# A change to a kernel

A Trainium2 kernel in Tile for eight cores. Each change is traced through the code before it is run; then its result is given, and at the end why.

## The inputs

From the reference program:

~~~python
kernel_name = 'mk_xattn_seq_d1_seqx_r4_2f29ba'
~~~

The reference program's inputs, by name, type and shape, before any split over the cores:

~~~text
x: bfloat16 [8, 256, 512]
ctx_2048: bfloat16 [8, 256, 512]
L0_xattn_ln1_w: bfloat16 [512]
L0_xattn_ln1_b: bfloat16 [512]
L0_xattn_ln2_w: bfloat16 [512]
L0_xattn_ln2_b: bfloat16 [512]
L0_xattn_maa_x: bfloat16 [512]
L0_xattn_maa_w1: bfloat16 [512, 160]
L0_xattn_maa_w2: bfloat16 [5, 32, 512]
L0_xattn_maa_stack: bfloat16 [5, 512]
L0_xattn_time_decay: bfloat16 [512]
L0_xattn_decay_w1: bfloat16 [512, 64]
L0_xattn_decay_w2: bfloat16 [64, 512]
L0_xattn_faaaa: bfloat16 [32, 16]
L0_xattn_Wr: bfloat16 [512, 512]
L0_xattn_Wk: bfloat16 [512, 512]
L0_xattn_Wv: bfloat16 [512, 512]
L0_xattn_Wg: bfloat16 [512, 512]
L0_xattn_Wo: bfloat16 [512, 512]
L0_xattn_gn_w: bfloat16 [512]
L0_xattn_gn_b: bfloat16 [512]
L0_xattn_ffn_maa_k: bfloat16 [512]
L0_xattn_ffn_maa_r: bfloat16 [512]
L0_xattn_ffn_Wk: bfloat16 [512, 512]
L0_xattn_ffn_Wr: bfloat16 [512, 512]
L0_xattn_ffn_Wv: bfloat16 [512, 512]
~~~

## The kernel

This version passes the check below. Lines that stand in the diff are not repeated here, as marked.

~~~python
import concourse.bass as bass
from concourse import mybir
from concourse.libnrt import CoreAddress, get_dma_mask_from_physical, logical_to_physical_core_id
ACT = mybir.ActivationFunctionType
ALU = mybir.AluOpType
ET = mybir.EngineType
BF = mybir.dt.bfloat16
F32 = mybir.dt.float32
PRE = "L0_xattn_"
EPS = 1e-5
NWARM = 8
def input_shard_spec():
    return {
        "x": (("core_a", "core_b", "hbm"), None, None),
        "ctx_2048": (("core_a", "core_b", "hbm"), None, None),
    }
def kernel(tc, ins, outs):
    nc = tc.nc
    g = {k[len(PRE):]: v for k, v in ins.items() if k.startswith(PRE)}
    x_d, ctx_d, out = ins["x"], ins["ctx_2048"], outs[0]
# ... lines 21 to 28 stand in the diff
        def big(name):
            return pa.tile([128, 1024], F32, name=name, tag="A")
        def bank(name, shape=(128, 512), dt=F32):
            return pt.tile(list(shape), dt, name=name, tag="T")
        fl = lambda t: t[:].rearrange("p h j t -> p (h j t)")
        q128 = lambda ap: ap.rearrange("(a p) -> a p", p=128)
        def hj(name, dt=BF):
            return tile([128, 2, 4, 128], dt, name)
        def jh(ap):
            return ap.rearrange("p (j h t) -> p h j t", j=4, h=2)
        with tc.manual_schedule(engines={ET.PE, ET.Activation, ET.DVE, ET.Pool, ET.SP}):
            eps = tile([128, 1], F32, "eps")
            dum = tile([128, 1], F32, "dum")
            V.memset(eps[:], EPS)
            S.activation(dum[:], eps[:], ACT.Abs_reciprocal_sqrt)
            x_sb = tile([128, 2, 512], BF, "x_sb")
            xv = x_d[0].rearrange("(h p) e -> p h e", h=2)
            rows1 = tile([40, 128], BF, "rows1")
            rows2 = tile([28, 128], BF, "rows2")
            for h in range(2):
                Y.dma_start(out=x_sb[:, h, :], in_=xv[:, h, :])
            Y.dma_start(out=rows1[0:4, :], in_=q128(g["ln1_w"][:]))
            Y.dma_start(out=rows1[4:8, :], in_=q128(g["ln1_b"][:]))
            Y.dma_start(out=rows1[8:16, :], in_=ctx_d[0, 0:2, :].rearrange("r (a p) -> (r a) p", p=128))
            Y.dma_start(out=rows1[16:20, :], in_=q128(g["maa_x"][:]))
            Y.dma_start(out=rows1[20:40, :], in_=g["maa_stack"][:, :].rearrange("i (a p) -> (i a) p", p=128))
            w1 = tile([128, 4, 160], BF, "w1")
            Y.dma_start(out=w1[:], in_=g["maa_w1"][:, :].rearrange("(a p) f -> p a f", p=128))
            wvn = tile([128, 4, 512], BF, "wvn")
# ... lines 58 to 64 stand in the diff
            Y.dma_start(out=dw1[:], in_=g["decay_w1"][:, :].rearrange("(a p) f -> p a f", p=128))
            Y.dma_start(out=dw2[0:64, :], in_=g["decay_w2"][:, :])
            Y.dma_start(out=dw2[64:65, :], in_=g["time_decay"][:].unsqueeze(0))
            WT = {}
            def load_t(n):
                WT[n] = tile([128, 4, 512], BF, "wt_" + n)
                Y.dma_start_transpose(out=WT[n][:], in_=g[n][:, :])
            load_t("Wk")
# ... lines 73 to 79 stand in the diff
                Y.dma_start(out=rows2[4 * n:4 * n + 4, :], in_=src)
            load_t("Wo")
            load_t("Wg")
            load_t("ffn_Wk")
            load_t("ffn_Wr")
            load_t("ffn_Wv")
            ident = tile([128, 128], BF, "ident")
            b1 = tile([128, 128], BF, "b1")
            ones = tile([128, 512], BF, "ones")
            V.memset(ones[:], 1.0)
            G.memset(ident[:], 0.0)
            G.affine_select(out=ident[:], in_=ident[:], compare_op=ALU.not_equal, fill=1.0, base=0,
                            pattern=[[-1, 128]], channel_multiplier=1)
            def hot(ap, n):
                for _ in range(n):
                    T.matmul(ap, lhsT=ones[:, 0:128], rhs=ones[:], start=True, stop=True, skip_group_check=True)
            def warm(n, w=512):
                wu = bank("wu")
                for _ in range(n):
                    T.matmul(wu[:, 0:w], lhsT=ones[:, 0:128], rhs=ones[:, 0:w], start=True, stop=True, skip_group_check=True)
            warm(NWARM)
            G.memset(b1[:], 1.0)
            bv = b1[:].rearrange("p (h d) -> p h d", d=16)
            G.affine_select(out=bv, in_=bv, compare_op=ALU.is_ge, fill=0.0, base=0,
                            pattern=[[-16, 8], [0, 16]], channel_multiplier=1)
            G.affine_select(out=bv, in_=bv, compare_op=ALU.is_ge, fill=0.0, base=15,
                            pattern=[[16, 8], [0, 16]], channel_multiplier=-1)
            b16 = tile([128, 128], BF, "b16")
            V.tensor_scalar(b16[:], b1[:], 1.0 / 16, None, ALU.mult)
            cmat = tile([128, 128], BF, "cmat")
            V.tensor_tensor(cmat[:], ident[:], b16[:], ALU.subtract)
            m4 = tile([128, 4], F32, "m4")
            lm_ = tile([128, 1], F32, "lm_")
            m8 = tile([128, 8], F32, "m8")
            V.reduce_sum(m8[:], ident[:].rearrange("p (i c) -> p c i", c=8), axis=mybir.AxisListType.X)
            V.reduce_sum(lm_[:], ident[:, 0:64], axis=mybir.AxisListType.X)
            V.reduce_sum(m4[:], b1[:, 0:128:16].rearrange("p (a v) -> p v a", v=4), axis=mybir.AxisListType.X)
            drep = tile([128, 4, 16, 16], F32, "drep")
            kbe = tile([128, 2, 512], BF, "kbe")
            kbo = tile([128, 2, 512], BF, "kbo")
            dh = tile([65, 256], BF, "dh")
            G.memset(drep[:, :, :, 0:1], 0.0)
            G.memset(kbe[:], 0.0)
            G.memset(kbo[:], 0.0)
            G.memset(dh[64:65, :], 1.0)
            cols1 = tile([128, 40], F32, "cols1")
            ln1w, ln1b, st0, st1 = (lambda j: cols1[:, j:j + 1]), (lambda j: cols1[:, 4 + j:5 + j]), cols1[:, 8:12], cols1[:, 12:16]
            mxc = lambda j: cols1[:, 16 + j:17 + j]
            st_1 = tile([128, 2, 6], F32, "st_1")
            mv_1 = tile([128, 2, 2], F32, "mv_1")
            sd_1 = tile([128, 2], F32, "sd_1")
# ... lines 131 to 146 stand in the diff
                    T.matmul(tp[:, 0:40], lhsT=rows1[:], rhs=ident[0:40, 0:40], start=True, stop=True)
            V.tensor_copy(cols1[:], tp[:, 0:40])
            S.activation(dum[:], sd_1[:, 1:2], ACT.Tanh)
            ext1 = tile([128, 4, 2, 136], BF, "ext1")
            V.tensor_copy(ext1[:, :, 0, 0:1], st1.unsqueeze(2))
            w1s = tile([128, 4, 160], BF, "w1s")
            for j in (0, 2, 1, 3):
                dst = ext1[:, j, :, 8:136].rearrange("p h (i c) -> p h c i", c=8)
                src = lnt[j // 2][:, j % 2, :, :].rearrange("p h (c i) -> p h c i", c=8)
                if j < 2:
# ... lines 157 to 163 stand in the diff
            V.tensor_copy(ext1[:, :, 1, 1:8], ext1[:, :, 1, 128:135])
# ... lines 165 to 188 stand in the diff
                for j in range(4):
                    T.matmul(pxr(ps, mm), lhsT=w1[:, j, c0:c0 + mm], rhs=xn[:, j], start=(j == 0), stop=False)
                for j in range(4):
                    T.matmul(pxr(ps, mm), lhsT=w1s[:, j, c0:c0 + mm], rhs=sx[:, j], start=False, stop=(j == 3))
            pre_lora(pxa, 0, 128)
# ... lines 194 to 214 stand in the diff
                V.tensor_tensor(lm[:], lm[:], xn, ALU.add)
            def proj(ps, src, w):
                for j in range(4):
                    for e in range(4):
                        T.matmul(ps[:, 256 * j:256 * j + 256], lhsT=w[:, e, 128 * j:128 * j + 128], rhs=src(e), start=(e == 0), stop=(e == 3))
            of_ = lambda t: (lambda e: t[:, e, :, :])
# ... lines 221 to 231 stand in the diff
            S.activation(dh[0:64, :], pd[:], ACT.Tanh)
            e1 = hj("e1", F32)
            kt, wt = hj("kt"), hj("wt")
            for j2 in range(2):
                pw = bank("pww%d" % j2)
                for j in range(2):
# ... lines 238 to 244 stand in the diff
            S.activation(kt[:], jh(pk[:]), ACT.Copy)
            ts = tile([128, 960], F32, "ts")
            wl = tile([128, 896], BF, "wl")
            src, off, n = fl(e1), 0, 512
# ... lines 249 to 259 stand in the diff
            T.matmul(tp[:, 0:28], lhsT=rows2[:, :], rhs=ident[0:28, 0:28], start=True, stop=True)
            cols2 = tile([128, 28], F32, "cols2")
            V.tensor_copy(cols2[:], tp[:, 0:28])
            uc = lambda j: cols2[:, j:j + 1]
            ln2w, ln2b = (lambda j: cols2[:, 12 + j:13 + j]), (lambda j: cols2[:, 16 + j:17 + j])
# ... lines 265 to 278 stand in the diff
                    T.matmul(pn[:, 512 * h:512 * h + 512], lhsT=lmv[:, e, h], rhs=wvc[:, e, :], start=(e == 0), stop=(e == 3))
            vz = tile([128, 8, 2, 512], BF, "vz")
            vn = tile([128, 2, 512], BF, "vn")
            def lr(t, l, s):
                return fl(t).rearrange("p (m s i c) -> p m s i c", s=2, i=l, c=8)[:, :, s, :, :]
            def wb(w, l, s):
                return w.rearrange("p (m s c) -> p m s c", s=2, c=8)[:, :, s, :].unsqueeze(2).to_broadcast([128, 64 // l, l, 8])
            kb, rf, rf16 = hj("kb"), hj("rf"), hj("rf16")
            f1 = lambda t, s: lr(t, 1, s).rearrange("p m i c -> p m (i c)")
            V.tensor_copy(f1(kb, 1), f1(kt, 1))
            V.tensor_tensor(f1(kb, 0), f1(kt, 0), f1(wt, 1), ALU.mult)
            V.tensor_tensor(lr(kb, 2, 0), lr(kb, 2, 0), wb(w2, 2, 1), ALU.mult)
            V.tensor_tensor(lr(kb, 4, 0), lr(kb, 4, 0), wb(w4, 4, 1), ALU.mult)
            def kb_transpose(lv):
                tpk = bank("tpk%d" % lv, (128, 2, 512), BF)
                for h in range(2):
                    for j in range(4):
                        T.transpose(tpk[:, h, 128 * j:128 * j + 128], kb[:, h, j, :], ident[:])
                return tpk
            k8n = tile([128, 2, 512], BF, "k8n")
# ... lines 299 to 306 stand in the diff
                S.activation(hv(dst[:])[:, :, s, :], hv(tpk[:])[:, :, s, :], ACT.Copy)
            pr_ps = big("pr")
            proj(pr_ps, of_(lmr), WT["Wr"])
# ... lines 310 to 333 stand in the diff
                V.tensor_tensor(lr(rf, 2, 1), lr(rf, 2, 1), wb(w2, 2, 0), ALU.mult)
                V.tensor_tensor(lr(rf, 4, 1), lr(rf, 4, 1), wb(w4, 4, 0), ALU.mult)
                V.tensor_tensor(lr(rf16, 8, 1), lr(rf, 8, 1), wb(w8, 8, 0), ALU.mult)
                sp2 = lambda t: t[:].rearrange("p h j (s t) -> p (h j) s t", s=2)[:, :, 0, :]
                V.tensor_copy(sp2(rf16), sp2(rf))
            v8 = lambda t: fl(t).rearrange("p (m n) -> p m n", n=64)
            chain = {1: v8(rt)}
            def band_a(d):
                n = 64 - 8 * d
                pr = tile([128, 16, n], BF, "pr%d" % d, tag="pr%d" % d)
                if d >= 2:
                    gd = tile([128, 16, 64], BF, "gd%d" % d, tag="gd%d" % (d % 3))
                    V.tensor_tensor(gd[:, :, 8 * d:64], chain[d - 1][:, :, 8 * d:64], v8(wt)[:, :, 8:64 - 8 * (d - 1)], ALU.mult)
                    chain[d] = gd[:]
                V.tensor_tensor(pr[:], (chain[d] if d else v8(rt))[:, :, 8 * d:64], v8(kt)[:, :, 0:n], ALU.mult)
                return pr
            def band_s(d, pr):
                n = 64 - 8 * d
                sbv = tile([128, 2, 8 * n], BF, "sbv%d" % d, tag="sbv%d" % d)
                if d >= 4:
                    ps = bank("sb%d" % d)
                    T.matmul(ps[:, 0:16 * n], lhsT=b1[:], rhs=pr[:], start=True, stop=True)
                    S.activation(sbv[:].rearrange("p b x -> p (b x)"), ps[:, 0:16 * n], ACT.Copy)
                    return sbv
                for b in range(2):
                    ps = bank("sb%d%d" % (d, b))
                    if d == 0:
                        for j in range(4):
                            T.matmul(ps[:, 128 * j:128 * j + 128], lhsT=ublk[:, j, :], rhs=pr[:, 8 * b + 2 * j:8 * b + 2 * j + 2, :], start=True, stop=True)
                    else:
                        T.matmul(ps[:, 0:8 * n], lhsT=b1[:], rhs=pr[:, 8 * b:8 * b + 8, :], start=True, stop=True)
                    S.activation(sbv[:, b, :], ps[:, 0:8 * n], ACT.Copy)
                return sbv
            def band_b(d, sbv):
                n = 64 - 8 * d
# ... lines 369 to 375 stand in the diff
                for j in range(4):
                    T.matmul(ps[:, j, :, 0:1], lhsT=ident[:], rhs=s0c[:, j, :].unsqueeze(2), start=True, stop=True)
                    for h in range(2):
                        nn = 8 - h
                        for s, kbx in ((0, kbe), (1, kbo)):
                            for q in range(4):
                                ch = 128 * j + 32 * q
                                T.matmul(ps[32 * q:32 * q + 32, j, :, 1 + 8 * h:1 + 8 * h + nn].rearrange("p d c -> p c d"),
# ... lines 384 to 391 stand in the diff
                for v in (2 * v2, 2 * v2 + 1):
                    pv = ps[:, 512 * (v % 2):512 * (v % 2) + 512].rearrange("p (j c d) -> p j c d", j=4, d=16)
                    for j in range(4):
                        for q in range(2):
# ... lines 396 to 433 stand in the diff
            a[3] = band_a(3)
            band_b(1, sv[1])
            r_decay()
            pg = big("pg")
            proj(pg, lambda e: lmg[:, e, :], WT["Wg"])
            sv[3] = band_s(3, a[3])
            band_b(2, sv[2])
            for d in (4, 5):
# ... lines 442 to 447 stand in the diff
            sv[5] = band_s(5, a[5])
            for d in (6, 7):
# ... lines 450 to 455 stand in the diff
            state8(1, 1)
            sv[6] = band_s(6, a[6])
            sv[7] = band_s(7, a[7])
            inter(s8, rf, 64, 0, range(8))
# ... lines 460 to 484 stand in the diff
                S.activation(sd[h][:].rearrange("p j t -> p (j t)"), pv2[h][:], ACT.Abs_reciprocal_sqrt, bias=eps[:, 0:1])
# ... lines 486 to 551 stand in the diff
            inter(s8, rf, 64, 1, range(8))
            gn_a(1)
# ... lines 554 to 571 stand in the diff
            ffn_k(0)
            ln2_b(1)
            ffn_kk(0)
            ffn_x(1, "k")
            ffn_x(1, "r")
            prr = big("prr")
            pf = big("pf")
            ffn_r(0)
            ffn_b1(0)
            ffn_k(1)
            ffn_kk(1)
            ffn_b2(0)
            ffn_r(1)
            ffn_b1(1)
            ffn_b2(1)
        with tc.collective(replica_groups=[list(range(8))], shared_outs=[every[0], every[1]], sems=2) as cc:
            for arm in tc.SwitchCoreId([ET.Pool, ET.SP], n=128):
                me_l = arm.logical
                rank = me_l % 8
                base = me_l - rank
                to0 = [get_dma_mask_from_physical(logical_to_physical_core_id(base + r, 0), logical_to_physical_core_id(base, 0)) for r in range(8)]
                if rank:
                    peer = CoreAddress.from_physical(logical_to_physical_core_id(base, 0))
                    for h in range(2):
                        cc.remote_dma(every[h][:, rank, :], mine[h][:], remote_sem=cc.sems[h], pid=peer.pnc, routing_id=peer.rid, dma_engine_mask=to0[rank])
                else:
                    cc.wait_entry_barrier(synchronizes=[])
                    for h in range(2):
                        o = out[:, 128 * h:128 * h + 128, :].rearrange("b p e -> p b e")
                        Y.dma_start(out=o[:, 0], in_=mine[h][:])
                        cc.wait_inc(cc.sems[h], sum(bin(m).count("1") for m in to0[1:]), acquire=[every[h]])
                        Y.dma_start(out=o[:, 1:8], in_=every[h][:, 1:8])
~~~

## The check

Each version is built for the chip and then run in the instruction-level simulator with its race detector on. The run must end, and the outputs must be finite and agree with the reference within bounds. A version can fail by a data race, a semaphore race, a deadlock, NaN or inf, wrong values, a read of memory that it has not written, or a refusal by the build. The simulator fills memory that was never written with NaN and refuses most reads of bytes that still belong to an earlier tile. Tile gives a tile its slot at its first write; tiles of one tag take their slots in the order in which the code first writes them, while other ready work may be reordered; a deadlock over slots is found when the kernel is built. The race detector takes semaphore waits and drains, with what follows from them, as order. Queue order serves between TensorE's matmuls and transposes, except in the row-tile case below; on another engine it does not order a compute instruction's write after an earlier compute instruction's read, whatever the distance. It also counts as data races, when nothing orders them, two engines on one PSUM bank and 32-partition quadrant, reads included; two matmuls from different row tiles of one tiling mode into one bank and quadrant; and two Pool instructions in which different Q7 cores both read or both write the same 16 partitions, the cores being counted from each operand's start partition. A wait on an engine's compute instruction covers its earlier compute instructions. Most reads of SBUF or PSUM bytes last written under another tensor's name are refused, padding included.

## Change 1, to the kernel above

~~~diff
--- before.py
+++ after.py
@@ -21,8 +21,8 @@
     V, S, G, T, Y = nc.vector, nc.scalar, nc.gpsimd, nc.tensor, nc.sync
     with (
         tc.sbuf_pool(name="sb", bufs=1) as sb,
-        tc.psum_pool(name="pa", bufs=3) as pa,
-        tc.psum_pool(name="pt", bufs=2) as pt,
+        tc.psum_pool(name="pa", bufs=2) as pa,
+        tc.psum_pool(name="pt", bufs=4) as pt,
     ):
         def tile(shape, dt, name, **kw):
             return sb.tile(shape, dt, name=name, **kw)
@@ -58,7 +58,6 @@
             Y.dma_start(out=wvn[:], in_=g["Wv"][:, :].rearrange("(a p) f -> p a f", p=128))
             m2a = tile([128, 512], BF, "m2a")
             m2b = tile([32, 512], BF, "m2b")
-            mstb = tile([1, 512], BF, "mstb")
             dw1 = tile([128, 4, 64], BF, "dw1")
             dw2 = tile([65, 512], BF, "dw2")
             Y.dma_start(out=m2a[:], in_=g["maa_w2"][0:4].rearrange("i k e -> (i k) e"))
@@ -73,7 +72,6 @@
             load_t("Wr")
             s0 = tile([128, 4, 16], BF, "s0")
             Y.dma_start(out=m2b[:], in_=g["maa_w2"][4])
-            Y.dma_start(out=mstb[:], in_=g["maa_stack"][4:5, :])
             Y.dma_start(out=s0[:], in_=ctx_d[0, 2:18, :].flatten().rearrange("(j p d) -> p j d", j=4, p=128))
             for n, nm in enumerate(["faaaa", "gn_w", "gn_b", "ln2_w", "ln2_b", "ffn_maa_k", "ffn_maa_r"]):
                 src = g[nm][:, :].rearrange("(a h) k -> a (h k)", a=4) if nm == "faaaa" else q128(g[nm][:])
@@ -131,16 +129,16 @@
             z1 = tile([128, 2, 512], BF, "z1")
             lnt = [bank("lnt%d" % i_, (128, 2, 2, 128), BF) for i_ in range(2)]
             def norm_a(src, st, mv, sd, h):
-                V.bn_stats(st[:, h, :], src[:, h, :])
+                V.bn_stats(st[:, h, :], src)
                 V.bn_aggr(mv[:, h, :], st[:, h, :])
                 S.activation(sd[:, h:h + 1], mv[:, h, 1:2], ACT.Abs_reciprocal_sqrt, bias=eps[:, 0:1])
             def norm_b(src, mv, sd, z, h):
-                V.tensor_scalar(z[:, h, :], src[:, h, :], mv[:, h, 0:1], sd[:, h:h + 1], ALU.subtract, ALU.mult)
-            norm_a(x_sb, st_1, mv_1, sd_1, 0)
-            norm_a(x_sb, st_1, mv_1, sd_1, 1)
-            tp = big("tp1")
+                V.tensor_scalar(z, src, mv[:, h, 0:1], sd[:, h:h + 1], ALU.subtract, ALU.mult)
+            norm_a(x_sb[:, 0, :], st_1, mv_1, sd_1, 0)
+            norm_a(x_sb[:, 1, :], st_1, mv_1, sd_1, 1)
+            tp = bank("tp1")
             for h in range(2):
-                norm_b(x_sb, mv_1, sd_1, z1, h)
+                norm_b(x_sb[:, h, :], mv_1, sd_1, z1[:, h, :], h)
                 for j in range(4):
                     T.transpose(lnt[j // 2][:, j % 2, h, :], z1[:, h, 128 * j:128 * j + 128], ident[:])
                 if h == 0:
@@ -157,7 +155,9 @@
                     V.tensor_scalar(dst, src, ln1w(j), ln1b(j), ALU.mult, ALU.add)
                 else:
                     S.activation(dst, src, ACT.Identity, bias=ln1b(j), scale=ln1w(j))
-            for j in range(4):
+            for j in range(2):
+                G.tensor_scalar(w1s[:, j, :], w1[:, j, :], mxc(j), None, ALU.mult)
+            for j in range(2, 4):
                 S.activation(w1s[:, j, :], w1[:, j, :], ACT.Copy, scale=mxc(j))
             V.tensor_copy(ext1[:, :, 0, 1:8], ext1[:, :, 0, 128:135])
             V.tensor_copy(ext1[:, :, 1, 0:1], ext1[:, :, 0, 135:136])
@@ -165,24 +165,11 @@
             xn = ext1[:, :, :, 8:136]
             sx = tile([128, 4, 2, 128], BF, "sx")
             V.tensor_tensor(sx[:], ext1[:, :, :, 0:128], xn, ALU.subtract)
-            wvc = tile([128, 4, 512], BF, "wvc")
-            wps = []
-            for hf in range(2):
-                ps = big("wvc%d" % hf)
-                wps.append(ps)
-                for e2 in range(2):
-                    e = 2 * hf + e2
-                    for a in range(4):
-                        T.matmul(ps[:, 512 * e2 + 128 * a:512 * e2 + 128 * a + 128], lhsT=wvn[:, a, 128 * e:128 * e + 128], rhs=cmat[:], start=True, stop=True)
-            def wvc_out(hf):
-                S.activation(wvc[:, 2 * hf:2 * hf + 2, :], wps[hf][:].rearrange("p (a f) -> p a f", a=2), ACT.Copy)
-            wvc_out(0)
             xnn = tile([128, 4, 257], BF, "xnn")
             sxn = tile([128, 4, 256], BF, "sxn")
             G.tensor_copy(xnn[:, :, 0:1], st1.unsqueeze(2))
             for h in range(2):
                 G.tensor_copy(xnn[:, :, 1 + 128 * h:129 + 128 * h].rearrange("p j (c i) -> p j i c", c=8), xn[:, :, h, :].rearrange("p j (i c) -> p j i c", c=8))
-            G.tensor_tensor(sxn[:], xnn[:, :, 0:256], xnn[:, :, 1:257], ALU.subtract)
             pxa = bank("pxa")
             pxr = lambda t, mm: t[0:mm, 0:256].rearrange("p (h t) -> p h t", h=2)
             def pre_lora(ps, c0, mm):
@@ -194,21 +181,36 @@
             xxa = tile([128, 256], BF, "xxa")
             xxb = tile([32, 256], BF, "xxb")
             S.activation(xxa[:], pxa[:, 0:256], ACT.Tanh)
-            wvc_out(1)
+            pxb = bank("pxb")
+            pre_lora(pxb, 128, 32)
+            S.activation(xxb[:].rearrange("p (h c i) -> p h i c", h=2, c=8), pxb[0:32, 0:256].rearrange("p (h i c) -> p h i c", h=2, c=8), ACT.Tanh)
+            def lora_mm(o, i, j):
+                lo = 32 * i if i < 4 else 0
+                mw, xx = (m2a, xxa) if i < 4 else (m2b, xxb)
+                T.matmul(o, lhsT=mw[lo:lo + 32, 128 * j:128 * j + 128], rhs=xx[lo:lo + 32, :], start=True, stop=True, tile_position=(lo, 0))
+            stk = lambda i, j: cols1[:, 20 + 4 * i + j:21 + 4 * i + j]
             def lora(i, nm):
                 ps = big("lora" + nm)
-                lo = 32 * i if i < 4 else 0
-                mw, xx = (m2a, xxa) if i < 4 else (m2b, xxb)
-                for j in range(4):
-                    o = ps[:, 256 * j:256 * j + 256]
-                    if i == 4:
-                        T.matmul(o, lhsT=mstb[:, 128 * j:128 * j + 128], rhs=ones[0:1, 0:256], start=True, stop=False)
-                    T.matmul(o, lhsT=mw[lo:lo + 32, 128 * j:128 * j + 128], rhs=xx[lo:lo + 32, :], start=(i < 4), stop=True, tile_position=(lo, 0))
+                for j in range(4):
+                    lora_mm(ps[:, 256 * j:256 * j + 256], i, j)
                 return ps
+            def lora_act(i, nm, dst):
+                for j2 in range(2):
+                    ps = bank("lora%s%d" % (nm, j2))
+                    for j in range(2):
+                        lora_mm(ps[:, 256 * j:256 * j + 256], i, 2 * j2 + j)
+                    for j in range(2):
+                        S.activation(dst[:, 2 * j2 + j, :], ps[:, 256 * j:256 * j + 256], ACT.Identity, bias=stk(i, 2 * j2 + j))
+            wvc = tile([128, 4, 512], BF, "wvc")
+            def wv_centre(e):
+                ps = bank("wvc%d" % e)
+                for a in range(4):
+                    T.matmul(ps[:, 128 * a:128 * a + 128], lhsT=wvn[:, a, 128 * e:128 * e + 128], rhs=cmat[:], start=True, stop=True)
+                S.activation(wvc[:, e, :], ps[:], ACT.Copy)
             def mix(ps, i, nm):
                 lm = tile([128, 4, 2, 128], BF, "lm" + nm)
                 for j in range(4):
-                    V.scalar_tensor_tensor(lm[:, j].rearrange("p h t -> p (h t)"), ps[:, 256 * j:256 * j + 256], cols1[:, 20 + 4 * i + j:21 + 4 * i + j],
+                    V.scalar_tensor_tensor(lm[:, j].rearrange("p h t -> p (h t)"), ps[:, 256 * j:256 * j + 256], stk(i, j),
                                            sx[:, j].rearrange("p h t -> p (h t)"), ALU.add, ALU.mult)
                 return lm
             def mix_add(lm):
@@ -221,11 +223,16 @@
             lw = lora(1, "w")
             lmw = mix(lw, 1, "w")
             lk = lora(0, "k")
+            for e in range(2):
+                wv_centre(e)
+            lmk = mix(lk, 0, "k")
+            mix_add(lmk)
+            lmr = tile([128, 4, 2, 128], BF, "lmr")
+            lora_act(3, "r", lmr[:].rearrange("p j h t -> p j (h t)"))
+            G.tensor_tensor(lmr[:], lmr[:], sx[:], ALU.mult)
             pd = bank("pd", (64, 256))
             for e in range(4):
                 T.matmul(pd[:], lhsT=dw1[:, e, :], rhs=xn[:, e], start=(e == 0), stop=False)
-            lmk = mix(lk, 0, "k")
-            mix_add(lmk)
             lv_ = lora(2, "v")
             for e in range(4):
                 T.matmul(pd[:], lhsT=dw1[:, e, :], rhs=lmw[:, e, :, :], start=False, stop=(e == 3))
@@ -238,7 +245,10 @@
                     jj = 2 * j2 + j
                     T.matmul(pw[:, 256 * j:256 * j + 256], lhsT=dw2[:, 128 * jj:128 * jj + 128], rhs=dh[:], start=True, stop=True)
                 S.activation(e1[:, :, 2 * j2:2 * j2 + 2, :], pw[:].rearrange("p (j h t) -> p h j t", j=2, h=2), ACT.Exp)
+            for e in range(2, 4):
+                wv_centre(e)
             lmv = mix(lv_, 2, "v")
+            mix_add(lmv)
             pk = big("pk")
             proj(pk, of_(lmk), WT["Wk"])
             S.activation(fl(wt), fl(e1), ACT.Exp, scale=-1.0)
@@ -249,11 +259,16 @@
             for _ in range(4):
                 pv = src.rearrange("p (m s c) -> p m s c", s=2, c=8)
                 dst = ts[:, off:off + n]
-                V.tensor_tensor(dst.rearrange("p (m c) -> p m c", c=8), pv[:, :, 0, :], pv[:, :, 1, :], ALU.add)
+                G.tensor_tensor(dst.rearrange("p (m c) -> p m c", c=8), pv[:, :, 0, :], pv[:, :, 1, :], ALU.add)
                 src, off, n = dst, off + n, n // 2
             S.activation(wl[:], ts[:, 0:896], ACT.Exp, scale=-1.0)
-            mix_add(lmv)
-            lr_ = lora(3, "r")
+            G.tensor_tensor(lmr[:], lmr[:], xn, ALU.add)
+            lmg = tile([128, 4, 256], BF, "lmg")
+            G.tensor_tensor(sxn[:], xnn[:, :, 0:256], xnn[:, :, 1:257], ALU.subtract)
+            s0m = tile([128, 4], F32, "s0m")
+            s0c = tile([128, 4, 16], BF, "s0c")
+            V.reduce_sum(s0m[:], s0[:], axis=mybir.AxisListType.X)
+            V.scalar_tensor_tensor(s0c[:], s0m[:].unsqueeze(2).to_broadcast([128, 4, 16]), -1.0 / 16, s0[:], ALU.mult, ALU.add)
             w2, w4, w8 = wl[:, 0:512], wl[:, 512:768], wl[:, 768:896]
             t16 = ts[:, 896:960].rearrange("p (h j c) -> p h j c", h=2, j=4)
             tp = bank("tp2")
@@ -265,14 +280,9 @@
             mkc = lambda j: cols2[:, 20 + j:21 + j]
             gnh = tile([128, 8], F32, "gnh")
             ublk = tile([128, 4, 128], BF, "ublk")
+            G.tensor_scalar(gnh[:], cols2[:, 4:12], 0.5, None, ALU.mult)
             for j in range(4):
                 G.tensor_scalar(ublk[:, j, :], b1[:], uc(j), None, ALU.mult)
-            G.tensor_scalar(gnh[:], cols2[:, 4:12], 0.5, None, ALU.mult)
-            wsc = {"Wow": WT["Wo"], "Wob": tile([128, 4, 512], BF, "wsWob", tag="wvn")}
-            def wo_scale(key, o_):
-                for j in range(4):
-                    G.tensor_scalar(wsc["Wo" + key][:, j, :], WT["Wo"][:, j, :], gnh[:, o_ + j:o_ + j + 1], None, ALU.mult)
-            wo_scale("b", 4)
             pn = big("vn")
             for h in range(2):
                 for e in range(4):
@@ -299,8 +309,6 @@
             tpk0 = kb_transpose(0)
             V.tensor_tensor(lr(kb, 8, 0), lr(kb, 8, 0), wb(w8, 8, 1), ALU.mult)
             tpk = kb_transpose(1)
-            lmr = mix(lr_, 3, "r")
-            mix_add(lmr)
             S.activation(vn[:].rearrange("p a f -> p (a f)"), pn[:], ACT.Copy)
             hv = lambda ap: ap.rearrange("p a (h s d) -> p (a h) s d", s=2, d=16)
             for s, dst in ((0, kbe), (1, kbo)):
@@ -310,24 +318,17 @@
             S.activation(vz[:, 0, :, :], vn[:], ACT.Copy, scale=m8[:, 0:1])
             for c in range(1, 8):
                 V.tensor_scalar(vz[:, c, :, :], vn[:], m8[:, c:c + 1], None, ALU.mult)
-            s0m = tile([128, 4], F32, "s0m")
-            s0c = tile([128, 4, 16], BF, "s0c")
-            V.reduce_sum(s0m[:], s0[:], axis=mybir.AxisListType.X)
-            V.scalar_tensor_tensor(s0c[:], s0m[:].unsqueeze(2).to_broadcast([128, 4, 16]), -1.0 / 16, s0[:], ALU.mult, ALU.add)
-            S.activation(k8n[:], tpk0[:], ACT.Copy, scale=lm_[:, 0:1])
-            pxb = bank("pxb")
-            pre_lora(pxb, 128, 32)
+            pvt = bank("pvt", (128, 2, 4, 128), BF)
+            for h in range(2):
+                for j in range(4):
+                    T.transpose(pvt[:, h, j, :], vn[:, h, 128 * j:128 * j + 128], ident[:])
             rt = hj("rt")
             S.activation(rt[:], jh(pr_ps[:]), ACT.Copy)
-            S.activation(xxb[:].rearrange("p (h c i) -> p h i c", h=2, c=8), pxb[0:32, 0:256].rearrange("p (h i c) -> p h i c", h=2, c=8), ACT.Tanh)
             for hh in range(2):
                 S.activation(drep[:, :, :, 1 + 8 * hh:9 + 7 * hh], t16[:, hh, :, 0:8 - hh].unsqueeze(2).to_broadcast([128, 4, 16, 8 - hh]), ACT.Exp, scale=-1.0)
-            pvt = bank("pvt", (128, 2, 4, 128), BF)
-            for h in range(2):
-                for j in range(4):
-                    T.transpose(pvt[:, h, j, :], vn[:, h, 128 * j:128 * j + 128], ident[:])
             vt = hj("vt")
-            lmg = tile([128, 4, 256], BF, "lmg")
+            S.activation(vt[:], pvt[:], ACT.Copy)
+            S.activation(k8n[:], tpk0[:], ACT.Copy, scale=lm_[:, 0:1])
             def r_decay():
                 V.tensor_copy(f1(rf, 0), f1(rt, 0))
                 V.tensor_tensor(f1(rf, 1), f1(rt, 1), f1(wt, 0), ALU.mult)
@@ -369,7 +370,7 @@
                 md = tile([128, 16, n], BF, "md%d" % d, tag="md%d" % (d % 4))
                 V.tensor_tensor(md[:], sbv[:].rearrange("p b (a n) -> p (b a) n", n=n), v8(vt)[:, :, 0:n], ALU.mult)
                 for b in range(2):
-                    T.matmul(OUT[:, b].rearrange("p j (h n) -> p (j h) n", h=2)[:, :, 8 * d:64],
+                    T.matmul(OUT[b][:].rearrange("p j (h n) -> p (j h) n", h=2)[:, :, 8 * d:64],
                              lhsT=ident[:], rhs=md[:, 8 * b:8 * b + 8, :], start=(d == 0), stop=False, skip_group_check=True)
             def state16():
                 ps = pa.tile([128, 4, 16, 16], F32, name="st16", tag="A")
@@ -384,8 +385,8 @@
                                          lhsT=kbx[:, h, ch:ch + 32], rhs=vz[:, 0:nn, h, ch + 16 * s:ch + 16 * s + 16],
                                          start=(s == 0), stop=(s == 1), tile_position=(0, 32 * q), skip_group_check=True)
                 return ps
-            s8 = tile([128, 16, 4, 4, 16], BF, "s8")
-            s16 = tile([128, 16, 4, 4, 16], BF, "s16")
+            s8 = [tile([128, 8, 4, 4, 16], BF, "s8%d" % h) for h in range(2)]
+            s16 = [tile([128, 8, 4, 4, 16], BF, "s16%d" % h) for h in range(2)]
             stc = tile([128, 4, 16, 16], BF, "stc")
             def state8(h, v2):
                 ps = big("st8%d%d" % (h, v2))
@@ -396,38 +397,36 @@
                             ch = 128 * j + 64 * q
                             T.matmul(pv[64 * q:64 * q + 64, j, :, :], lhsT=k8n[:, h, ch:ch + 64],
                                      rhs=vz[:, :, h, ch + 16 * v:ch + 16 * v + 16], start=True, stop=True, tile_position=(0, 64 * q))
-                    S.activation(s8[:, 8 * h:8 * h + 8, :, v, :].rearrange("p c j d -> p j c d"), pv, ACT.Copy, scale=m4[:, v:v + 1])
+                    S.activation(s8[h][:, :, :, v, :].rearrange("p c j d -> p j c d"), pv, ACT.Copy, scale=m4[:, v:v + 1])
             def inter(sx_, rr_, lo, h, c8s):
                 for c8 in c8s:
                     for j in range(4):
                         for q in range(2):
                             sl = slice(64 * q, 64 * q + 64)
-                            T.matmul(OUT[sl, h, j, lo + c8:128:8], lhsT=sx_[sl, 8 * h + c8, j, :, :].rearrange("p s d -> p (s d)"), rhs=rr_[sl, h, j, lo + c8:128:8],
+                            T.matmul(OUT[h][sl, j, lo + c8:128:8], lhsT=sx_[h][sl, c8, j, :, :].rearrange("p s d -> p (s d)"), rhs=rr_[sl, h, j, lo + c8:128:8],
                                      start=False, stop=(lo == 0 and c8 == 7), tile_position=(64 * q, 64 * q), skip_group_check=True)
-            a, sv = {}, {}
+            a, sv, OUT = {}, {}, []
             ps16 = state16()
-            lg = lora(4, "g")
             a[0] = band_a(0)
             a[1] = band_a(1)
-            S.activation(vt[:], pvt[:], ACT.Copy)
             sv[0] = band_s(0, a[0])
             sv[1] = band_s(1, a[1])
             a[2] = band_a(2)
             V.tensor_tensor_scan(stc[:].rearrange("p j d c -> p (j d c)"), drep[:].rearrange("p j d c -> p (j d c)"), ps16[:].rearrange("p j d c -> p (j d c)"), 0.0, ALU.mult, ALU.add)
-            def s16_mask(p_):
-                o = s16[:, :, :, p_, :].rearrange("p c j d -> p j d c")
-                if p_ < 2:
-                    V.tensor_scalar(o, stc[:], m4[:, p_:p_ + 1], None, ALU.mult)
+            def s16_mask(h, p_):
+                o = s16[h][:, :, :, p_, :].rearrange("p c j d -> p j d c")
+                i_ = stc[:, :, :, 8 * h:8 * h + 8]
+                if h == 0:
+                    V.tensor_scalar(o, i_, m4[:, p_:p_ + 1], None, ALU.mult)
                 else:
-                    S.activation(o, stc[:], ACT.Copy, scale=m4[:, p_:p_ + 1])
-            S.activation(lmg[:].rearrange("p j t -> p (j t)"), lg[:], ACT.Copy)
+                    S.activation(o, i_, ACT.Copy, scale=m4[:, p_:p_ + 1])
+            lora_act(4, "g", lmg)
             G.tensor_tensor(lmg[:], lmg[:], sxn[:], ALU.mult)
             G.tensor_tensor(lmg[:], lmg[:], xnn[:, :, 1:257], ALU.add)
-            wo_scale("w", 0)
             state8(0, 0)
-            OUT = pa.tile([128, 2, 4, 128], F32, name="OUT", tag="A")
+            OUT.extend(bank("OUT%d" % h, (128, 4, 128)) for h in range(2))
             for p_ in range(4):
-                s16_mask(p_)
+                s16_mask(0, p_)
             band_b(0, sv[0])
             state8(0, 1)
             sv[2] = band_s(2, a[2])
@@ -442,6 +441,8 @@
                 a[d] = band_a(d)
             gth = tile([128, 1024], BF, "gth")
             S.activation(gth[:], pg[:], ACT.Tanh, scale=0.5)
+            for p_ in range(4):
+                s16_mask(1, p_)
             state8(1, 0)
             band_b(3, sv[3])
             sv[4] = band_s(4, a[4])
@@ -450,6 +451,11 @@
                 a[d] = band_a(d)
             gn = tile([128, 4, 2, 128], BF, "gn")
             V.scalar_tensor_tensor(gn[:].rearrange("p j h t -> p (j h t)"), gth[:], 1.0, pg[:], ALU.add, ALU.mult)
+            gnw = tile([128, 4, 2, 128], BF, "gnw")
+            gnb = tile([128, 4, 2, 128], BF, "gnb")
+            for j in range(4):
+                V.tensor_scalar(gnw[:, j], gn[:, j], gnh[:, j:j + 1], None, ALU.mult)
+                V.tensor_scalar(gnb[:, j], gn[:, j], gnh[:, 4 + j:5 + j], None, ALU.mult)
             inter(s16, rf16, 0, 0, range(8))
             band_b(4, sv[4])
             band_b(5, sv[5])
@@ -460,25 +466,25 @@
             band_b(6, sv[6])
             band_b(7, sv[7])
             S.activation(dum[:], gth[:, 0:1], ACT.Abs_reciprocal_sqrt, bias=eps[:, 0:1], scale=0.0)
-            x1 = tile([128, 2, 512], BF, "x1")
-            st_2 = tile([128, 2, 6], F32, "st_2")
-            mv_2 = tile([128, 2, 2], F32, "mv_2")
-            sd_2 = tile([128, 2], F32, "sd_2")
-            z2 = tile([128, 2, 512], BF, "z2")
-            ext2 = tile([128, 4, 257], BF, "ext2")
-            V.tensor_copy(ext2[:, :, 0:1], st0.unsqueeze(2))
-            sx2 = tile([128, 4, 256], BF, "sx2")
+            x1 = [tile([128, 512], BF, "x1%d" % h) for h in range(2)]
+            st_2 = [tile([128, 1, 6], F32, "st_2%d" % h) for h in range(2)]
+            mv_2 = [tile([128, 1, 2], F32, "mv_2%d" % h) for h in range(2)]
+            sd_2 = [tile([128, 1], F32, "sd_2%d" % h) for h in range(2)]
+            z2 = [tile([128, 512], BF, "z2%d" % h) for h in range(2)]
+            ext2 = [tile([128, 4, 129], BF, "ext2%d" % h) for h in range(2)]
+            V.tensor_copy(ext2[0][:, :, 0:1], st0.unsqueeze(2))
+            sx2 = [tile([128, 4, 128], BF, "sx2%d" % h) for h in range(2)]
             yT = [tile([128, 4, 128], BF, "yT%d" % h) for h in range(2)]
             sq, sd, og, pv2 = {}, {}, {}, {}
             nat = lambda t: t.rearrange("p j (c i) -> p j i c", c=8)
             prm = lambda t: t.rearrange("p j (i c) -> p j i c", c=8)
-            px = big("px")
+            px = [bank("px%d" % h) for h in range(2)]
             def gn_a(h):
                 sq[h] = tile([128, 512], BF, "sq%d" % h)
                 sd[h] = tile([128, 4, 128], BF, "sdv%d" % h)
                 og[h] = tile([128, 4, 128], BF, "og%d" % h)
-                S.activation(sq[h][:], OUT[:, h].rearrange("p j t -> p (j t)"), ACT.Square)
-                V.tensor_tensor(nat(og[h][:]), prm(OUT[:, h]), nat(gn[:, :, h]), ALU.mult)
+                S.activation(sq[h][:], OUT[h][:].rearrange("p j t -> p (j t)"), ACT.Square)
+                V.tensor_tensor(nat(og[h][:]), prm(OUT[h][:]), nat(gnw[:, :, h]), ALU.mult)
             def gn_v(h):
                 pv2[h] = bank("pvar%d" % h)
                 T.matmul(pv2[h][:], lhsT=b16[:], rhs=sq[h][:], start=True, stop=True)
@@ -486,66 +492,67 @@
                 V.tensor_tensor(nat(yT[h][:]), nat(og[h][:]), prm(sd[h][:]), ALU.mult)
             def gn_b(h):
                 for e in range(4):
-                    T.matmul(px[:, 512 * h:512 * h + 512], lhsT=gn[:, e, h, :], rhs=wsc["Wob"][:, e, :], start=(e == 0), stop=False)
+                    T.matmul(px[h][:], lhsT=gnb[:, e, h, :], rhs=WT["Wo"][:, e, :], start=(e == 0), stop=False)
             def gn_w(h):
                 for e in range(4):
-                    T.matmul(px[:, 512 * h:512 * h + 512], lhsT=yT[h][:, e, :], rhs=wsc["Wow"][:, e, :], start=False, stop=(e == 3))
-            th_ = tile([128, 2, 512], BF, "th_")
-            fm = tile([128, 2, 512], BF, "fm")
+                    T.matmul(px[h][:], lhsT=yT[h][:, e, :], rhs=WT["Wo"][:, e, :], start=False, stop=(e == 3))
+            th_ = [tile([128, 512], BF, "th%d" % h) for h in range(2)]
+            fm = [tile([128, 512], BF, "fm%d" % h) for h in range(2)]
             mine = [tile([128, 512], BF, "mine%d" % h) for h in range(2)]
             every_ = tile([128, 2, 8, 512], BF, "every", tag="vz")
             every = [every_[:, h] for h in range(2)]
             l2 = {}
             def ln2_a(h):
-                V.tensor_tensor(x1[:, h, :], px[:, 512 * h:512 * h + 512], x_sb[:, h, :], ALU.add)
+                V.tensor_tensor(x1[h][:], px[h][:], x_sb[:, h, :], ALU.add)
             def ln2_s(h):
-                norm_a(x1, st_2, mv_2, sd_2, h)
+                norm_a(x1[h][:], st_2[h], mv_2[h], sd_2[h], 0)
             def ln2_z(h):
-                norm_b(x1, mv_2, sd_2, z2, h)
+                norm_b(x1[h][:], mv_2[h], sd_2[h], z2[h][:], 0)
                 l2[h] = [bank("l2%d%d" % (h, i_), (128, 2, 128), BF) for i_ in range(2)]
                 for j in range(4):
-                    T.transpose(l2[h][j // 2][:, j % 2, :], z2[:, h, 128 * j:128 * j + 128], ident[:])
+                    T.transpose(l2[h][j // 2][:, j % 2, :], z2[h][:, 128 * j:128 * j + 128], ident[:])
             def ln2_b(h):
-                sl = slice(128 * h, 128 * h + 128)
                 for j in (0, 2, 1, 3):
-                    dst = ext2[:, j, 1 + 128 * h:129 + 128 * h]
+                    dst = ext2[h][:, j, 1:129]
                     if j < 2:
                         V.tensor_scalar(dst, l2[h][j // 2][:, j % 2, :], ln2w(j), ln2b(j), ALU.mult, ALU.add)
                     else:
                         S.activation(dst, l2[h][j // 2][:, j % 2, :], ACT.Identity, bias=ln2b(j), scale=ln2w(j))
-                V.tensor_tensor(sx2[:, :, sl], ext2[:, :, sl], ext2[:, :, 1 + 128 * h:129 + 128 * h], ALU.subtract)
+                V.tensor_tensor(sx2[h][:], ext2[h][:, :, 0:128], ext2[h][:, :, 1:129], ALU.subtract)
+                if h == 0:
+                    V.tensor_copy(ext2[1][:, :, 0:1], ext2[0][:, :, 128:129])
             kk = {}
             xkr = {}
             def ffn_x(h, n_):
-                sl = slice(128 * h, 128 * h + 128)
                 xkr[h, n_] = tile([128, 4, 128], BF, "x%s%d" % (n_, h))
                 t = xkr[h, n_]
                 if n_ == "r":
-                    G.tensor_tensor(t[:], sx2[:, :, sl], cols2[:, 24:28].unsqueeze(2).to_broadcast([128, 4, 128]), ALU.mult)
-                    G.tensor_tensor(t[:], t[:], ext2[:, :, 1 + 128 * h:129 + 128 * h], ALU.add)
+                    G.tensor_tensor(t[:], sx2[h][:], cols2[:, 24:28].unsqueeze(2).to_broadcast([128, 4, 128]), ALU.mult)
+                    G.tensor_tensor(t[:], t[:], ext2[h][:, :, 1:129], ALU.add)
                     return
                 for e in range(4):
-                    V.scalar_tensor_tensor(t[:, e, :], sx2[:, e, sl], mkc(e), ext2[:, e, 1 + 128 * h:129 + 128 * h], ALU.mult, ALU.add)
+                    V.scalar_tensor_tensor(t[:, e, :], sx2[h][:, e, :], mkc(e), ext2[h][:, e, 1:129], ALU.mult, ALU.add)
             def ffn_k(h):
-                for j in range(4):
-                    o = pkk[:, 512 * h + 128 * j:512 * h + 128 * j + 128]
+                pkk[h] = bank("pkk%d" % h)
+                for j in range(4):
+                    o = pkk[h][:, 128 * j:128 * j + 128]
                     for e in range(4):
                         T.matmul(o, lhsT=WT["ffn_Wk"][:, e, 128 * j:128 * j + 128], rhs=xkr[h, "k"][:, e, :], start=(e == 0), stop=(e == 3))
             def ffn_kk(h):
                 rl = tile([128, 512], BF, "rl%d" % h)
-                S.activation(rl[:], pkk[:, 512 * h:512 * h + 512], ACT.Relu, scale=0.5 ** 0.5)
+                S.activation(rl[:], pkk[h][:], ACT.Relu, scale=0.5 ** 0.5)
                 kk[h] = tile([128, 4, 128], BF, "kk%d" % h)
                 V.tensor_tensor(kk[h][:].rearrange("p j t -> p (j t)"), rl[:], rl[:], ALU.mult)
             def ffn_r(h):
                 for e in range(4):
                     T.matmul(prr[:, 512 * h:512 * h + 512], lhsT=xkr[h, "r"][:, e, :], rhs=WT["ffn_Wr"][:, e, :], start=(e == 0), stop=(e == 3))
-                S.activation(th_[:, h, :], prr[:, 512 * h:512 * h + 512], ACT.Tanh, scale=0.5)
+                S.activation(th_[h][:], prr[:, 512 * h:512 * h + 512], ACT.Tanh, scale=0.5)
             def ffn_b1(h):
                 for e in range(4):
                     T.matmul(pf[:, 512 * h:512 * h + 512], lhsT=kk[h][:, e, :], rhs=WT["ffn_Wv"][:, e, :], start=(e == 0), stop=(e == 3))
             def ffn_b2(h):
-                V.scalar_tensor_tensor(fm[:, h, :], th_[:, h, :], 1.0, pf[:, 512 * h:512 * h + 512], ALU.add, ALU.mult)
-                V.tensor_tensor(mine[h][:], fm[:, h, :], x1[:, h, :], ALU.add)
+                V.scalar_tensor_tensor(fm[h][:], th_[h][:], 1.0, pf[:, 512 * h:512 * h + 512], ALU.add, ALU.mult)
+                V.tensor_tensor(mine[h][:], fm[h][:], x1[h][:], ALU.add)
             gn_a(0)
             inter(s16, rf16, 0, 1, range(8))
             gn_v(0)
@@ -554,18 +561,19 @@
             gn_b(0)
             gn_w(0)
             gn_b(1)
-            pkk = big("pkk")
+            hb = big("hb")
+            pkk = {}
             gn_v(1)
-            hot(pkk[:, 0:512], 2)
+            hot(hb[:, 0:512], 2)
             ln2_a(0)
             ln2_s(0)
             gn_w(1)
             ln2_z(0)
-            hot(pkk[:, 0:512], 3)
+            hot(hb[:, 0:512], 3)
             ln2_b(0)
             ln2_a(1)
             ln2_s(1)
-            S.activation(dum[:], sd_2[:, 1:2], ACT.Tanh)
+            S.activation(dum[:], sd_2[1][:], ACT.Tanh)
             ffn_x(0, "k")
             ffn_x(0, "r")
             ln2_z(1)
~~~

### Trace

1. The hunks in order.
   - Pools: `pa` goes from 3 to 2 buffers, `pt` from 2 to 4.
   - `mstb` and its DMA go.
   - `norm_a`/`norm_b` take slices, and `tp1` moves to tag T.
   - `w1s` is split between Pool and ACT.
   - The `wvc` block becomes `wv_centre` on tag T.
   - `pxb`/`xxb` move forward, and `lora_act` is added on tag T.
   - `lmr` now uses ACT and Pool; the `ts` chain moves to Pool.
   - `s0m`/`s0c`, `sxn`, `lmg` and `pvt` move; `wo_scale` goes.
   - `OUT`, `px`, `s8`, `s16`, `x1`, `st_2`, `mv_2`, `sd_2`, `z2`, `ext2`, `sx2`, `th_`, `fm` and `pkk` are split by half.
   - `gnw` and `gnb` are new, and `hb` takes the warm matmuls.

2. PSUM space. A `big` tile is 1024 fp32 = 4096 B = 2 banks, and a `bank` tile is 1 bank. Before: 3·2 + 2 = 8. After: 2·2 + 4 = 8. The Trainium skill's PSUM page gives 8 banks per partition, so it fits exactly.

3. Tag A, two slots, by first write: lora w, lora k, lora v, pk, vn, pr, st16, st800, st801, pg, st810, st811, hb, prr, pf.
   - lora v needs lora w: `lmw = mix(lw, 1, "w")` stands before it.
   - pk needs lora k (`lmk = mix(...)`, before); vn needs lora v (`lmv = mix(...)`, before).
   - pr needs pk (`kt`); st16 needs vn (`S.activation(vn...)`); st800 needs pr (`rt`).
   - st801 needs st16, whose reader is the scan, placed before.
   - pg and st810 need the st8 copies by ACT, both earlier. st811 can follow st810 or pg; both have earlier readers.
   - pf follows `hb`, whose last `hot` is earlier on PE.
   No cycle.

4. Tag T, four slots. wu, lnt0, lnt1, tp1 fill four; pxa then needs wu, which only PE wrote.
   - Middle: tpk0, tpk1 and pvt are live together, three of four, and the copies `kbe`/`kbo`, `vt`, `k8n` precede the first band bank that would need a fourth release.
   - From `band_b(0, sv[0])` OUT0 and OUT1 hold two slots, and the sb banks rotate in the other two, each freed by an ACT copy in the same function.
   - Tail: pvar0, px0, px1, pvar1. OUT0 is read by `gn_a(0)` and OUT1 by `gn_a(1)`, both before `gn_b(0)`. At `ln2_z(0)` only px1 remains beside l200 and l201, since `ln2_a(0)` has read px0. l210, l211, pkk0 and pkk1 are at most four.
   No deadlock is seen.

5. Accumulation bits. Does the split OUT lose a `first_mm`? Each OUT[b] is a bank, and d = 0 covers columns 0 to 63 of all eight (j h), which is 512 columns, with `start=(d == 0)`. Later writes use `start=False`. px0 starts in `gn_b(0)` at e == 0 and continues in `gn_w(0)` in its own bank. Closed.

6. Row tiles. `lora_act` writes two matmuls of 256 columns at one `tile_position=(lo, 0)`, 96 for r and 0 for g, so each bank sees one row tile. `lora` is the same. `inter` puts row tiles 0 and 64 on partitions 0–63 and 64–127, which are different quadrants. Closed.

7. Indices. `stk(4, 3)` is cols1[:, 39:40], the last of 40; columns 20 to 39 come from `rows1[20:40]`, the maa_stack rows, so `mstb` has a replacement. `s16_mask(1, p_)` reads stc columns 8–15 into [128,4,16,8]; both sides match, and all four p_ are written before `inter(s16, rf16, 0, 1, ...)`. `ext2[1]` column 0 is written inside `ln2_b(0)`, before `ln2_b(1)` reads it.

8. Values. Scaling Wo's rows by gnh is replaced by scaling gn's partitions by gnh[j] and gnh[4+j]. Both index the contraction, so the product is the same apart from rounding. lmr = (lora + stk)·sx + xn, as `mix` and `mix_add` did. Closed.

9. Legality on Pool. The operands of the work newly on Pool (`w1s`, `w1`, `cols1`, `e1`, `ts`, `lmr`, `sx`, `xn`) are all SBUF, and every one starts at partition 0, so the Q7 cores match. PSUM is read only by ACT and DVE. Closed.

10. SBUF space. Every tile of `sb` (bufs=1, one slot per tag) is printed, and a rough total sits near the limit, so it is added in bytes per partition, each slot padded to 32 B.
   - 4096 B: wvn, seven WT, drep, wvc, e1, two s8, two s16 = 15 → 61440. vz with `every` 16384 → 77824.
   - 2048 B: x_sb, kbe, kbo, z1, sx, sxn, four lm tiles, kt, wt, lmg, vn, kb, rf, rf16, k8n, rt, vt, three gd tags, stc, gth, gn, gnw, gnb, plus pairs or quads x1, z2, sx2, yT, sq, sdv, og, th, fm, mine, x-k/x-r (two units), rl, kk = 42 → 86016; sum 163840.
   - pr 32·288 = 9216, sbv 9216, md 32·(64+56+48+40) = 6656 → 188928.
   - ts 3840, wl 1792, ext1 2176, w1 and w1s 2560 → 199296.
   - m2a, m2b, dw2, ones, ublk 5120 → 204416. dw1, dh, xxa, xxb 2048 → 206464. rows1, rows2, ident, b1, b16, cmat 1536 → 208000.
   - xnn 2056 → 2080; ext2 2·1056 = 2112; s0, s0c, cols2 384; cols1 160 → 212736.
   - eps, dum, m4, lm_, m8, mv_1, sd_1, s0m, gnh 288; st_1 64; st_2, mv_2, sd_2 pairs 192 → 213280.

11. Compare with the limit. The Trainium skill's SBUF page gives 224 KiB active less 16 KiB of DMA-descriptor scratch, about 208 KiB = 212992 B. The total is 288 B over. The version before was 213280 − 4096 (gnw, gnb) + 1024 (mstb) − 96 (extra bytes of split tiles, mostly padding) = 210112 B, which fits, in line with its passing. `wsWob` frees nothing, because it shared tag "wvn" and wvn remains.

12. Does padding decide? Without any padding the total drops by 380 B to 212900 B, 92 B under. With slots padded to 32 B per partition it stays over. The page's "≈208" leaves a margin of doubt, but the printed figures say the pool does not fit.

13. Weighing. Slots, banks, indices, operands and values all close. The only fault is SBUF space: `gnw` and `gnb` add 4 KiB against 1 KiB removed, ending 288 B past the limit. It would be met at the build, before any run. The forecast is a refusal for lack of space, held moderately because the margin is thin.

Verdict before the run: the build refuses it (chance of passing: 36 in 100).

### Result

The version was refused by the build.

~~~text
ValueError: Not enough space for pool "sb" with 208.28125 kb per partition, max_allocated=0 in MemoryType.SB. There was 207.8740234375 kb per partition left
Pool allocated at kernel.py:29
~~~

## Trying a fix

Steps 10 and 11 found it: their 213280 B is the message's 208.28125 kb; 207.8740234375 kb left is 212863 B, so 417 B are missing. `gnw` and `gnb` set it off. The repair gives `gnw` the equally large slot of `z1`, last read by the first transposes.

~~~diff
--- before.py
+++ after.py
@@ -452,5 +452,5 @@
             gn = tile([128, 4, 2, 128], BF, "gn")
             V.scalar_tensor_tensor(gn[:].rearrange("p j h t -> p (j h t)"), gth[:], 1.0, pg[:], ALU.add, ALU.mult)
-            gnw = tile([128, 4, 2, 128], BF, "gnw")
+            gnw = tile([128, 4, 2, 128], BF, "gnw", tag="z1")
             gnb = tile([128, 4, 2, 128], BF, "gnb")
             for j in range(4):
~~~

One 2048 B slot goes, so the pool needs 211232 B and 1631 B stay free. `every` on tag `vz` shows that a tile's name is its default tag. All reads of `z1` come long before the first write of `gnw`, which the four `j` writes fill entirely, so no slot cycle or foreign bytes arise. The remaining risk is a fault in the PSUM rotation or Pool work that the refusal hid. Chance of passing: 85 in 100.

The patched version passed the check.

The run confirms that one shared slot makes the pool fit, and that no second fault of PSUM rotation or Pool work was hidden for the check. The patched version was not run on a chip. It cures the fault and takes back no part of the change. `gnw` only has to wait for the transposes that read `z1`. No other place needs mending.

## Why change 1 failed

The rule is that all slots of pool `sb` together must fit in what the build has left per partition. With `bufs=1` each tag keeps one slot, as large as its largest tile, even after that tile's last use.

Before the change the pool needed 210112 B, which left 2751 B free. The change adds two slots of 2048 B, drops the 1024 B of `mstb` and adds 96 B, mostly padding, by splitting `mv_2`, `sd_2` and `ext2`. That is 3168 B more.

On a chip. The build refuses this version, so no program exists and nothing reaches a chip.

The trace in hindsight. The forecast was right and for the right cause. Step 10 decided it: its sum agrees with the build's to the byte, so the 32 B padding and the tile list are both confirmed.

Step 11 is false in taking 212992 B as the limit and in "288 B over": less was left, and the excess is 417 B. Step 13 repeats "288 B past the limit". Step 12 is false in "92 B under": its unpadded 212900 B is still 37 B above what was left, so padding does not decide. The skill page's "≈208" is only approximate, and the refusal settles that doubt.

To carry over. When a change adds tiles to a pool with `bufs=1` that is already near full, add every tag's slot in bytes, padded to 32 B, and check whether a removed tile owned its slot or merely shared another's tag. The nominal 208 KiB is only approximate: here 129 B less was left, so a total that close to it is settled by the build's own figure.
